# Second linear layer as single 512-column matmuls over a shared weight-and-expert ring, with expert loads, output stores and GpSimd bias work rescheduled

A Trainium2 kernel in raw Bass, reviewed for correctness before it was run.

## The reference

~~~python
import numpy as np
import jax
import jax.numpy as jnp
def _softmax(x, axis=-1):
    return jax.nn.softmax(x, axis=axis)
def _gelu(x):
    return jax.nn.gelu(x, approximate=True)
def _silu(x):
    return jax.nn.silu(x)
def _sigmoid(x):
    return jax.nn.sigmoid(x)
def _layernorm(x, axis=-1, eps=1e-05):
    m = jnp.mean(x, axis=axis, keepdims=True)
    v = jnp.var(x, axis=axis, keepdims=True)
    return (x - m) / jnp.sqrt(v + eps)
def _scatter_add(tgt, idx, src, axis=0):
    return tgt.at[idx].add(src)
def _segment_sum(src, seg, n):
    return jax.ops.segment_sum(src, seg, n)
kernel_name = 'mk_cond_resid_d2_seqx_r2_81a4c7'
def setup_inputs(seed: int=0):
    np.random.seed(seed)
    _w = jnp.asarray
    def _rec_inputs():
        import jax
        import jax.numpy as jnp
        _rk = jax.random.key(seed)
        x = -0.0003929 + 0.9999 * jax.random.normal(jax.random.fold_in(_rk, 1), (64, 128, 512), jnp.float32)
        _lenS = 128 - jax.random.randint(jax.random.fold_in(_rk, 7), (64,), 0, max(1, 128 // 4) + 1, jnp.int32)
        _lenS2 = 128 - jax.random.randint(jax.random.fold_in(_rk, 8), (64,), 0, max(1, 128 // 4) + 1, jnp.int32)
        itok_B_0_63 = jax.random.randint(jax.random.fold_in(_rk, 11), (64,), 0, 64, jnp.int32)
        itok_B_0_15 = jax.random.randint(jax.random.fold_in(_rk, 12), (64,), 0, 16, jnp.int32)
        return (x, itok_B_0_63, itok_B_0_15)
    x, itok_B_0_63, itok_B_0_15 = _rec_inputs()
    def _L0_cond_setup():
        import jax, jax.numpy as jnp
        import numpy as np
        NUM_CATEGORIES = 64
        INPUT_DIM = 512
        HIDDEN_DIM = 512
        B = 128
        S = 64
        key = jax.random.key(seed)
        kx, kc, kw = jax.random.split(key, 3)
        x = jax.random.normal(kx, (B, S, INPUT_DIM), dtype=jnp.float32)
        cat_ids = jax.random.randint(kc, (B,), 0, NUM_CATEGORIES, dtype=jnp.int32)
        W = 0.02 * jax.random.normal(kw, (NUM_CATEGORIES, INPUT_DIM, HIDDEN_DIM), dtype=jnp.float32)
        b = jnp.zeros((NUM_CATEGORIES, HIDDEN_DIM), dtype=jnp.float32)
        return {'x': x, 'cat_ids': cat_ids, 'W': W, 'b': b}
    _L0_cond_all = _L0_cond_setup()
    _L0_cond_in = {k: v for k, v in _L0_cond_all.items() if k in ('W', 'b')}
    del _L0_cond_all
    def _L1_cond_setup():
        import jax, jax.numpy as jnp
        import numpy as np
        B, N, DIM = (32, 512, 512)
        HID = 2048
        PART = 128
        OUT = 512
        SHARED = OUT - PART
        E = 16
        key = jax.random.key(seed)
        ks = jax.random.split(key, 8)
        s = 0.02
        return {'x': jax.random.normal(ks[0], (B, N, DIM), dtype=jnp.float32), 'indices': jax.random.randint(ks[1], (B,), 0, E, dtype=jnp.int64), 'fc1_w': jax.random.normal(ks[2], (HID, DIM), dtype=jnp.float32) * s, 'fc1_b': jnp.zeros((HID,), dtype=jnp.float32), 'fc2_w': jax.random.normal(ks[3], (SHARED, HID), dtype=jnp.float32) * s, 'fc2_b': jnp.zeros((SHARED,), dtype=jnp.float32), 'experts_w': jax.random.normal(ks[4], (E, PART, HID), dtype=jnp.float32) * s, 'experts_b': jnp.zeros((E, PART), dtype=jnp.float32)}
    _L1_cond_all = _L1_cond_setup()
    _L1_cond_in = {k: v for k, v in _L1_cond_all.items() if k in ('fc1_w', 'fc1_b', 'fc2_w', 'fc2_b', 'experts_w', 'experts_b')}
    del _L1_cond_all
    return {'x': x, 'itok_B_0_63': itok_B_0_63, 'itok_B_0_15': itok_B_0_15, 'L0_cond_W': _L0_cond_in['W'], 'L0_cond_b': _L0_cond_in['b'], 'L1_cond_fc1_w': _L1_cond_in['fc1_w'], 'L1_cond_fc1_b': _L1_cond_in['fc1_b'], 'L1_cond_fc2_w': _L1_cond_in['fc2_w'], 'L1_cond_fc2_b': _L1_cond_in['fc2_b'], 'L1_cond_experts_w': _L1_cond_in['experts_w'], 'L1_cond_experts_b': _L1_cond_in['experts_b']}
def reference(x, itok_B_0_63, itok_B_0_15, L0_cond_W, L0_cond_b, L1_cond_fc1_w, L1_cond_fc1_b, L1_cond_fc2_w, L1_cond_fc2_b, L1_cond_experts_w, L1_cond_experts_b):
    import jax
    import jax.numpy as jnp
    def _L0_cond_ref(x, cat_ids, W, b):
        import jax, jax.numpy as jnp
        import numpy as np
        NUM_CATEGORIES = 64
        INPUT_DIM = 512
        HIDDEN_DIM = 512
        B = 128
        S = 64
        selected_W = W[cat_ids]
        selected_b = b[cat_ids]
        out = jnp.einsum('bsd,bdh->bsh', x, selected_W) + selected_b[:, None, :]
        return out
    def _L1_cond_ref(x, indices, fc1_w, fc1_b, fc2_w, fc2_b, experts_w, experts_b):
        import jax, jax.numpy as jnp
        import numpy as np
        B, N, DIM = (32, 512, 512)
        HID = 2048
        PART = 128
        OUT = 512
        SHARED = OUT - PART
        E = 16
        h = jax.nn.gelu(jnp.einsum('bnd,hd->bnh', x, fc1_w) + fc1_b, approximate=False)
        shared = jnp.einsum('bnh,sh->bns', h, fc2_w) + fc2_b
        We = experts_w[indices]
        be = experts_b[indices]
        expert_x = jnp.einsum('bnh,bph->bnp', h, We) + be[:, None, :]
        return jnp.concatenate([shared, expert_x], axis=-1)
    x = x + _L0_cond_ref(x, itok_B_0_63, L0_cond_W, L0_cond_b)
    x = x + _L1_cond_ref(x, itok_B_0_15, L1_cond_fc1_w, L1_cond_fc1_b, L1_cond_fc2_w, L1_cond_fc2_b, L1_cond_experts_w, L1_cond_experts_b)
    return x
_drawn_inputs = setup_inputs
def setup_inputs(seed=0):
    import zlib
    import numpy as np
    out = dict(_drawn_inputs(seed))
    spreads = {'L0_cond_b': (0.0, 0.1),
     'L1_cond_fc1_b': (0.0, 0.1),
     'L1_cond_fc2_b': (0.0, 0.1),
     'L1_cond_experts_b': (0.0, 0.1)}
    factors = {}
    for name, (base, spread) in spreads.items():
        noise = np.random.default_rng([zlib.crc32(name.encode()), seed]).standard_normal(out[name].shape)
        drawn = base * np.exp(spread * noise) if base else spread * noise
        out[name] = jnp.asarray(drawn.astype(out[name].dtype))
    for name, factor in factors.items():
        out[name] = (out[name] * factor).astype(out[name].dtype)
    return out
~~~

## The kernel before

This version passed the check below.

~~~python
import concourse.bass as bass
from concourse import mybir
from contextlib import ExitStack
F32 = mybir.dt.float32
F32R = mybir.dt.float32r
I32 = mybir.dt.int32
ALU = mybir.AluOpType
ACT = mybir.ActivationFunctionType
P = 128
def build(nc, x, cat_ids, exp_ids, l0_w, l0_b, fc1_w, fc1_b, fc2_w, fc2_b, exp_w, exp_b, out):
    B, S, D = x.shape
    HID = fc1_w.shape[0]
    SHARED = fc2_w.shape[0]
    PART = exp_w.shape[1]
    assert S == P and PART == P and D == 4 * P and SHARED + PART == D
    GB = 4
    NG = B // GB
    KD = D // P
    NC = HID // P
    assert NC == GB * KD
    NS = SHARED // P
    NQ = HID // D
    PAIR = 2
    NP = NC // PAIR
    WSLOTS = 4
    NPREP = NC + NS * NQ
    ctx = ExitStack()
    with ctx:
        def sb(name, shape, dt=F32):
            return ctx.enter_context(nc.sbuf_tensor(name, shape, dt))
        def pb(name):
            return ctx.enter_context(nc.psum_tensor(name, [P, 512], F32))
        def sem(name):
            return ctx.enter_context(nc.semaphore(name))
        w1 = sb("w1", [P, 2, KD, HID], F32R)
        w2 = sb("w2", [P, 2, NC, SHARED], F32R)
        b1 = sb("b1", [P, NC])
        b1_rows = sb("b1_rows", [NC, P])
        b2_all = sb("b2_all", [P, SHARED])
        ident = sb("ident", [P, P])
        cats = sb("cats", [1, B], I32)
        exps = sb("exps", [1, B], I32)
        w_raw = sb("w_raw", [P, WSLOTS, D])
        w_split = sb("w_split", [P, 2, 2, D], F32R)
        x_raw = sb("x_raw", [P, 2, D])
        x_t = sb("x_t", [P, 2, KD, S], F32R)
        b0_all = sb("b0_all", [P, D])
        y = sb("y", [P, GB, D])
        y_t = sb("y_t", [P, 2, KD, GB, S], F32R)
        g_raw = sb("g_raw", [P, 2, GB * S])
        h = sb("h", [P, 2, 2, GB * S], F32R)
        e_raw = sb("e_raw", [P, 2, GB, PAIR * P])
        e = sb("e", [P, 2, 2, GB, PART], F32R)
        be_all = sb("be_all", [P, GB, PART])
        resid = sb("resid", [P, GB, D])
        ps_out = [pb(f"ps_out{b}") for b in range(GB)]
        ps_h = pb("ps_h")
        ps_y = pb("ps_y")
        ps_e = pb("ps_e")
        ps_t = pb("ps_t")
        consts_in = sem("consts_in")
        prep_in = [sem(f"prep_in{i}") for i in range(4)]
        w_in = [sem(f"w_in{i}") for i in range(WSLOTS)]
        x_in = [sem(f"x_in{i}") for i in range(2)]
        b0_in = sem("b0_in")
        be_in = sem("be_in")
        e_in = [sem(f"e_in{i}") for i in range(2)]
        out_stored = sem("out_stored")
        ident_zeroed = sem("ident_zeroed")
        ident_ready = sem("ident_ready")
        xb_ready = sem("xb_ready")
        resid_ready = sem("resid_ready")
        b1_turned = sem("b1_turned")
        prep_turned = sem("prep_turned")
        x_turned = sem("x_turned")
        y_turned = sem("y_turned")
        e_turned = sem("e_turned")
        l0_done = sem("l0_done")
        fc1_done = sem("fc1_done")
        fc2_done = sem("fc2_done")
        b1_ready = sem("b1_ready")
        prep_hi = sem("prep_hi")
        w_hi = sem("w_hi")
        x_hi = sem("x_hi")
        y_hi = sem("y_hi")
        e_hi = sem("e_hi")
        gelu_done = sem("gelu_done")
        prep_lo = sem("prep_lo")
        w_lo = sem("w_lo")
        x_lo = sem("x_lo")
        y_lo = sem("y_lo")
        e_lo = sem("e_lo")
        h_hi = sem("h_hi")
        h_lo = sem("h_lo")
        y_ready = sem("y_ready")
        out_ready = sem("out_ready")
        N_CONST = 5
        def after(eng, s, value):
            if not (isinstance(value, int) and value <= 0):
                eng.wait_ge(s, value)
        def prep_of_step(j):
            lo = NPREP * j // NC
            return range(lo, NPREP * (j + 1) // NC)
        def prep_raw(t):
            return e_raw[:, (t % 4) // 2, 2 * (t % 2):2 * (t % 2) + 2, :].rearrange("p b n -> p (b n)")
        def prep_bank(t):
            return ps_out[t % GB]
        def prep_dst(t, half):
            if t < NC:
                return w1[:, half, :, t * P:(t + 1) * P]
            s, q = (t - NC) // NQ, (t - NC) % NQ
            return w2[:, half, 4 * q:4 * q + 4, s * P:(s + 1) * P]
        def prep_src(t):
            if t < NC:
                return fc1_w[t * P:(t + 1) * P, :]
            s, q = (t - NC) // NQ, (t - NC) % NQ
            return fc2_w[s * P:(s + 1) * P, q * D:(q + 1) * D]
        def four(bank):
            return bank[:, :].rearrange("p (k n) -> p k n", k=4)
        def groups(eng, body):
            body(0, True)
            with eng.Fori(1, NG - 1) as g:
                body(g, True)
            body(NG - 1, False)
        block = ctx.enter_context(nc.Block())
        @block.sync
        def _(sp):
            def index(table, position, count):
                return sp.value_load(table[0:1, bass.ds(position, 1)], min_val=0, max_val=count - 1)
            def load_l0(G, b, k):
                if k == 0:
                    cat = index(cats, G * GB + b, l0_w.shape[0])
                    load_l0.cat = cat
                    after(sp, x_turned, G * GB + b - 1)
                    after(sp, xb_ready, G * GB + b - 1)
                    sp.dma_start(x_raw[:, b % 2, :], x[bass.ds(G * GB + b, 1), :, :].rearrange("o s d -> (o s) d"))\
                      .then_inc(x_in[b % 2], 16)
                    after(sp, xb_ready, G * GB + b)
                    sp.dma_start(b0_all[:, :], l0_b[bass.ds(cat, 1), :].to_broadcast([P, D])).then_inc(b0_in, 16)
                after(sp, w_lo, G * NC + b * KD + k - WSLOTS + 1)
                sp.dma_start(w_raw[:, k, :], l0_w[bass.ds(load_l0.cat, 1), k * P:(k + 1) * P, :]
                             .rearrange("o d n -> (o d) n")).then_inc(w_in[k], 16)
            def load_experts(g, pr, idx):
                after(sp, e_turned, g * NC + PAIR * (pr - 1))
                for b in range(GB):
                    sp.dma_start(e_raw[:, pr % 2, b, :], exp_w[bass.ds(idx[b], 1), :, pr * PAIR * P:(pr + 1) * PAIR * P]
                                 .rearrange("o p n -> (o p) n")).then_inc(e_in[pr % 2], 16)
            def load_expert_bias(G, idx):
                after(sp, resid_ready, G * GB)
                for b in range(GB):
                    sp.dma_start(be_all[:, b, :], exp_b[bass.ds(idx[b], 1), :].to_broadcast([P, PART]))\
                      .then_inc(be_in, 16)
            def store(g):
                for b in range(GB):
                    after(sp, out_ready, g * GB + b + 1)
                    sp.dma_start(out[bass.ds(g * GB + b, 1), :, :].rearrange("o s d -> (o s) d"), resid[:, b, :])\
                      .then_inc(out_stored, 16)
            sp.dma_start(cats[:, :], cat_ids.rearrange("(o n) -> o n", o=1)).then_inc(consts_in, 16)
            sp.dma_start(exps[:, :], exp_ids.rearrange("(o n) -> o n", o=1)).then_inc(consts_in, 16)
            sp.dma_start(b1_rows[:, :], fc1_b.rearrange("(c p) -> c p", p=P)).then_inc(consts_in, 16)
            sp.dma_start(b2_all[:, :], fc2_b.rearrange("(o n) -> o n", o=1).to_broadcast([P, SHARED]))\
              .then_inc(consts_in, 16)
            sp.wait_ge(consts_in, 16 * (N_CONST - 1))
            for j in range(NC):
                load_l0(0, j // KD, j % KD)
                for t in prep_of_step(j):
                    after(sp, prep_turned, t - 3)
                    sp.dma_start(prep_raw(t), prep_src(t)).then_inc(prep_in[t % 4], 16)
            sp.wait_ge(prep_turned, NPREP)
            def body(g, more):
                idx = [index(exps, g * GB + b, exp_w.shape[0]) for b in range(GB)]
                for c in range(NC):
                    if c == 0:
                        load_experts(g, 0, idx)
                        load_expert_bias(g, idx)
                    if c % PAIR == 0 and c // PAIR + 1 < NP:
                        load_experts(g, c // PAIR + 1, idx)
                    if more:
                        load_l0(g + 1, c // KD, c % KD)
                store(g)
            groups(sp, body)
            sp.wait_ge(out_stored, 16 * B)
        @block.gpsimd
        def _(pool):
            nc.gpsimd.memset(ident[:, :], 0.0).then_inc(ident_zeroed, 1)
            pool.wait_ge(ident_zeroed, 1)
            nc.gpsimd.affine_select(out=ident[:, :], in_=ident[:, :], compare_op=ALU.not_equal, fill=1.0,
                                    base=0, pattern=[[-1, P]], channel_multiplier=1).then_inc(ident_ready, 1)
            def add_b0(G, b):
                after(pool, x_in[b % 2], 16 * (G * (GB // 2) + b // 2 + 1))
                after(pool, b0_in, 16 * (G * GB + b + 1))
                after(pool, resid_ready, (G - 1) * GB + b + 1)
                nc.gpsimd.tensor_tensor(y[:, b, :], x_raw[:, b % 2, :], b0_all[:, :], ALU.add).then_inc(xb_ready, 1)
            def add_out_bias(G, b):
                after(pool, y_turned, G * GB + b + 1)
                after(pool, out_stored, G * GB * 16)
                if b == 0:
                    after(pool, be_in, (G + 1) * GB * 16)
                nc.gpsimd.tensor_tensor(resid[:, b, 0:SHARED], y[:, b, 0:SHARED], b2_all[:, :], ALU.add)
                nc.gpsimd.tensor_tensor(resid[:, b, SHARED:D], y[:, b, SHARED:D], be_all[:, b, :], ALU.add)\
                    .then_inc(resid_ready, 1)
            for b in range(GB):
                add_b0(0, b)
            pool.wait_ge(consts_in, 16 * (N_CONST - 1))
            def body(g, more):
                for b in range(GB):
                    add_out_bias(g, b)
                if more:
                    for b in range(GB):
                        add_b0(g + 1, b)
            groups(pool, body)
        @block.scalar
        def _(act):
            def w_high(G, j):
                after(act, w_in[j % WSLOTS], 16 * (G * (NC // WSLOTS) + j // WSLOTS + 1))
                after(act, l0_done, G * NC + j - 1)
                nc.scalar.copy(w_split[:, j % 2, 0, :], w_raw[:, j % WSLOTS, :]).then_inc(w_hi, 1)
            def x_high(G, b):
                after(act, x_turned, G * GB + b + 1)
                after(act, l0_done, G * NC + b * KD)
                nc.scalar.copy(x_t[:, 0, :, :], four(ps_t)).then_inc(x_hi, 1)
            def y_high(G, b):
                after(act, y_turned, G * GB + b + 1)
                nc.scalar.copy(y_t[:, 0, :, b, :], four(ps_t if b % 2 == 0 else ps_e)).then_inc(y_hi, 1)
            def e_high(g, c):
                after(act, e_turned, g * NC + c + 1)
                after(act, fc2_done, (g * NC + c - 1) * GB)
                nc.scalar.copy(e[:, c % 2, 0, :, :], ps_e[:, :].rearrange("p (b n) -> p b n", b=GB)).then_inc(e_hi, 1)
            def gelu(g, c):
                after(act, fc1_done, g * NC + c + 1)
                after(act, h_lo, g * NC + c - 1)
                nc.scalar.activation(g_raw[:, c % 2, :], ps_h[:, :], ACT.Gelu, bias=b1[:, c:c + 1])\
                    .then_inc(gelu_done, 1)
            act.wait_ge(b1_turned, 1)
            nc.scalar.copy(b1[:, :], ps_e[:, 0:NC]).then_inc(b1_ready, 1)
            for j in range(NC):
                if j % KD == 0:
                    x_high(0, j // KD)
                w_high(0, j)
                for t in prep_of_step(j):
                    act.wait_ge(prep_turned, t + 1)
                    nc.scalar.copy(prep_dst(t, 0), four(prep_bank(t))).then_inc(prep_hi, 1)
            for b in range(GB):
                y_high(0, b)
            act.wait_ge(b1_ready, 1)
            def body(g, more):
                for c in range(NC):
                    e_high(g, c)
                    if more:
                        if c % KD == 0:
                            x_high(g + 1, c // KD)
                        w_high(g + 1, c)
                    gelu(g, c)
                if more:
                    for b in range(GB):
                        y_high(g + 1, b)
            groups(act, body)
        @block.vector
        def _(dve):
            def minus(dst, whole, high):
                return nc.vector.tensor_tensor(dst, whole, high.bitcast(F32), ALU.subtract)
            def w_low(G, j):
                after(dve, w_hi, G * NC + j + 1)
                minus(w_split[:, j % 2, 1, :], w_raw[:, j % WSLOTS, :], w_split[:, j % 2, 0, :]).then_inc(w_lo, 1)
            def x_low(G, b):
                after(dve, x_hi, G * GB + b + 1)
                minus(x_t[:, 1, :, :], four(ps_t), x_t[:, 0, :, :]).then_inc(x_lo, 1)
            def y_low(G, b):
                after(dve, y_hi, G * GB + b + 1)
                minus(y_t[:, 1, :, b, :], four(ps_t if b % 2 == 0 else ps_e), y_t[:, 0, :, b, :]).then_inc(y_lo, 1)
            def y_sum(G, b):
                after(dve, l0_done, G * NC + (b + 1) * KD)
                after(dve, xb_ready, G * GB + b + 1)
                nc.vector.tensor_tensor(y[:, b, :], ps_y[:, :], y[:, b, :], ALU.add).then_inc(y_ready, 1)
            def e_low(g, c):
                after(dve, e_hi, g * NC + c + 1)
                minus(e[:, c % 2, 1, :, :], ps_e[:, :].rearrange("p (b n) -> p b n", b=GB), e[:, c % 2, 0, :, :])\
                    .then_inc(e_lo, 1)
            def h_high(g, c):
                after(dve, gelu_done, g * NC + c + 1)
                after(dve, fc2_done, (g * NC + c - 1) * GB)
                nc.vector.tensor_copy(h[:, c % 2, 0, :], g_raw[:, c % 2, :]).then_inc(h_hi, 1)
            def h_low(g, c):
                after(dve, h_hi, g * NC + c + 1)
                minus(h[:, c % 2, 1, :], g_raw[:, c % 2, :], h[:, c % 2, 0, :]).then_inc(h_lo, 1)
            def result(g, b):
                after(dve, fc2_done, (g * NC + NC - 1) * GB + b + 1)
                after(dve, resid_ready, g * GB + b + 1)
                nc.vector.tensor_tensor(resid[:, b, :], ps_out[b][:, :], resid[:, b, :], ALU.add).then_inc(out_ready, 1)
            for j in range(NC):
                if j % KD == 0:
                    x_low(0, j // KD)
                w_low(0, j)
                for t in prep_of_step(j):
                    dve.wait_ge(prep_hi, t + 1)
                    minus(prep_dst(t, 1), four(prep_bank(t)), prep_dst(t, 0)).then_inc(prep_lo, 1)
                if j % KD == KD - 1:
                    y_sum(0, j // KD)
            for b in range(GB):
                y_low(0, b)
            def body(g, more):
                for c in range(NC):
                    e_low(g, c)
                    if more:
                        if c % KD == 0:
                            x_low(g + 1, c // KD)
                        w_low(g + 1, c)
                    h_high(g, c)
                    if more and c % KD == KD - 1:
                        y_sum(g + 1, c // KD)
                    h_low(g, c)
                if more:
                    for b in range(GB):
                        y_low(g + 1, b)
                for b in range(GB):
                    result(g, b)
            groups(dve, body)
        @block.tensor
        def _(pe):
            def turn(bank, tiles):
                for n, tile in enumerate(tiles):
                    last = nc.tensor.transpose(bank[:, n * P:(n + 1) * P], tile, ident[:, :])
                return last
            def turn_x(G, b):
                after(pe, x_in[b % 2], 16 * (G * (GB // 2) + b // 2 + 1))
                if b == 0:
                    after(pe, y_lo, G * GB)
                after(pe, x_lo, G * GB + b)
                turn(ps_t, [x_raw[:, b % 2, k * P:(k + 1) * P] for k in range(KD)]).then_inc(x_turned, 1)
            def turn_y(G, b):
                after(pe, y_ready, G * GB + b + 1)
                if b == 0:
                    after(pe, x_lo, (G + 1) * GB)
                elif b == 1:
                    after(pe, e_lo, G * NC)
                else:
                    after(pe, y_lo, G * GB + b - 1)
                turn(ps_t if b % 2 == 0 else ps_e, [y[:, b, k * P:(k + 1) * P] for k in range(KD)])\
                    .then_inc(y_turned, 1)
            def turn_e(g, c):
                if c % PAIR == 0:
                    pr = c // PAIR
                    after(pe, e_in[pr % 2], 16 * GB * (g * (NP // 2) + pr // 2 + 1))
                if c == 0:
                    after(pe, y_lo, (g + 1) * GB)
                else:
                    after(pe, e_lo, g * NC + c)
                off = (c % PAIR) * P
                turn(ps_e, [e_raw[:, (c // PAIR) % 2, b, off:off + P] for b in range(GB)]).then_inc(e_turned, 1)
            def l0_slice(G, j):
                b, k = j // KD, j % KD
                if k == 0:
                    after(pe, x_lo, G * GB + b + 1)
                    after(pe, y_ready, G * GB + b)
                after(pe, w_lo, G * NC + j + 1)
                for n, (a, w) in enumerate(((0, 0), (0, 1), (1, 0))):
                    last = nc.tensor.matmul(ps_y[:, :], x_t[:, a, k, :], w_split[:, j % 2, w, :],
                                            start=(k == 0 and n == 0), stop=(k == KD - 1 and n == 2))
                last.then_inc(l0_done, 1)
            def fc1(g, c):
                if c == 0:
                    after(pe, y_lo, (g + 1) * GB)
                after(pe, gelu_done, g * NC + c)
                for k in range(KD):
                    for n, (a, w) in enumerate(((0, 0), (1, 0), (0, 1))):
                        last = nc.tensor.matmul(ps_h[:, :], w1[:, w, k, c * P:(c + 1) * P],
                                                y_t[:, a, k, :, :].rearrange("p b s -> p (b s)"),
                                                start=(k == 0 and n == 0), stop=(k == KD - 1 and n == 2))
                last.then_inc(fc1_done, 1)
            def fc2(g, c):
                after(pe, h_lo, g * NC + c + 1)
                after(pe, e_lo, g * NC + c + 1)
                for b in range(GB):
                    if c == 0:
                        after(pe, out_ready, (g - 1) * GB + b + 1)
                    for n, (a, w) in enumerate(((0, 0), (0, 1), (1, 0))):
                        left = h[:, c % 2, a, b * S:(b + 1) * S]
                        nc.tensor.matmul(ps_out[b][:, 0:SHARED], left, w2[:, w, c, :],
                                         start=(c == 0 and n == 0), stop=False, skip_group_check=True)
                        last = nc.tensor.matmul(ps_out[b][:, SHARED:D], left, e[:, c % 2, w, b, :],
                                                start=False, stop=(c == NC - 1 and n == 2), skip_group_check=True)
                    last.then_inc(fc2_done, 1)
            pe.wait_ge(ident_ready, 1)
            pe.wait_ge(consts_in, 16 * (N_CONST - 1))
            nc.tensor.transpose(ps_e[:, 0:NC], b1_rows[:, :], ident[0:NC, 0:NC]).then_inc(b1_turned, 1)
            for j in range(NC):
                if j % KD == 0:
                    turn_x(0, j // KD)
                for t in prep_of_step(j):
                    pe.wait_ge(prep_in[t % 4], 16 * (t // 4 + 1))
                    after(pe, prep_lo, t - 3)
                    turn(prep_bank(t), [prep_raw(t)[:, n * P:(n + 1) * P] for n in range(4)]).then_inc(prep_turned, 1)
                l0_slice(0, j)
            pe.wait_ge(b1_ready, 1)
            for b in range(GB):
                turn_y(0, b)
            pe.wait_ge(prep_lo, NPREP)
            def body(g, more):
                for c in range(NC):
                    turn_e(g, c)
                    if more and c % KD == 0:
                        turn_x(g + 1, c // KD)
                    fc1(g, c)
                    if more:
                        l0_slice(g + 1, c)
                    if more and c == NC - 1:
                        turn_y(g + 1, 0)
                        turn_y(g + 1, 1)
                    if c >= 1:
                        fc2(g, c - 1)
                    if more and c == NC - 1:
                        turn_y(g + 1, 2)
                        turn_y(g + 1, 3)
                fc2(g, NC - 1)
            groups(pe, body)
_INS = ["x", "itok_B_0_63", "itok_B_0_15", "L0_cond_W", "L0_cond_b", "L1_cond_fc1_w", "L1_cond_fc1_b",
        "L1_cond_fc2_w", "L1_cond_fc2_b", "L1_cond_experts_w", "L1_cond_experts_b"]
def kernel(**inputs):
    import numpy as np
    import concourse.bacc as bacc
    from concourse.bass_utils import run_bass_kernel_spmd
    nc = bacc.Bacc("TRN2", target_bir_lowering=False, num_devices=1)
    arrays, args = {}, []
    for name in _INS:
        a = np.ascontiguousarray(inputs[name])
        arrays[f"in_{name}"] = a
        args.append(nc.dram_tensor(f"in_{name}", a.shape, mybir.dt.from_np(a.dtype), kind="ExternalInput").ap())
    result = nc.dram_tensor("out_0", arrays["in_x"].shape, F32, kind="ExternalOutput").ap()
    build(nc, *args, result)
    r = run_bass_kernel_spmd(nc, [arrays], core_ids=[0])
    return r.results[0]["out_0"]
~~~

## The change

The change replaces the two matmuls per term of the second layer, 384 shared columns and 128 expert columns, with one 512-column matmul. Its moving operand is a two-piece access pattern over one tensor that holds `w2` and a small ring, and GpSimd copies the last 128 shared columns into the ring between the experts of two batch rows. Expert loads move from the SP queue to the Activation queue and are issued two pairs ahead. The store of a group moves into the next group's loop so that SP does not hold up the next loads, and GpSimd's adds are spread over the chunk loop.

~~~diff
--- before.py
+++ after.py
@@ -32,9 +32,13 @@
             return ctx.enter_context(nc.psum_tensor(name, [P, 512], F32))
         def sem(name):
             return ctx.enter_context(nc.semaphore(name))
         w1 = sb("w1", [P, 2, KD, HID], F32R)
-        w2 = sb("w2", [P, 2, NC, SHARED], F32R)
+        W2_SIZE = 2 * NC * SHARED
+        RING_SIZE = 2 * 2 * (GB // 2) * (3 * P)
+        w2e = sb("w2e", [P, W2_SIZE + RING_SIZE], F32R)
+        w2 = w2e[:, 0:W2_SIZE].rearrange("p (w c n) -> p w c n", w=2, c=NC)
+        ring = w2e[:, W2_SIZE:].rearrange("p (s w q v n) -> p s w q v n", s=2, w=2, q=GB // 2, v=3)
         b1 = sb("b1", [P, NC])
         b1_rows = sb("b1_rows", [NC, P])
         b2_all = sb("b2_all", [P, SHARED])
         ident = sb("ident", [P, P])
@@ -49,9 +53,8 @@
         y_t = sb("y_t", [P, 2, KD, GB, S], F32R)
         g_raw = sb("g_raw", [P, 2, GB * S])
         h = sb("h", [P, 2, 2, GB * S], F32R)
         e_raw = sb("e_raw", [P, 2, GB, PAIR * P])
-        e = sb("e", [P, 2, 2, GB, PART], F32R)
         be_all = sb("be_all", [P, GB, PART])
         resid = sb("resid", [P, GB, D])
         ps_out = [pb(f"ps_out{b}") for b in range(GB)]
         ps_h = pb("ps_h")
@@ -67,8 +70,9 @@
         e_in = [sem(f"e_in{i}") for i in range(2)]
         out_stored = sem("out_stored")
         ident_zeroed = sem("ident_zeroed")
         ident_ready = sem("ident_ready")
+        last_ready = sem("last_ready")
         xb_ready = sem("xb_ready")
         resid_ready = sem("resid_ready")
         b1_turned = sem("b1_turned")
         prep_turned = sem("prep_turned")
@@ -114,8 +118,16 @@
             if t < NC:
                 return fc1_w[t * P:(t + 1) * P, :]
             s, q = (t - NC) // NQ, (t - NC) % NQ
             return fc2_w[s * P:(s + 1) * P, q * D:(q + 1) * D]
+        def experts_of(slot, half):
+            return ring[:, slot, half, :, 0:3:2, :]
+        def fc2_columns(c, slot, half, b):
+            first = (half * NC + c) * SHARED
+            second = W2_SIZE + ((slot * 2 + half) * (GB // 2) + b // 2) * 3 * P + (b % 2) * P
+            return bass.AP(w2e, first, [[W2_SIZE + RING_SIZE, P], [second - first, 2], [1, 2 * P]])
+        def experts_in_bank():
+            return ps_e[:, :].rearrange("p (q v n) -> p q v n", q=GB // 2, v=2)
         def four(bank):
             return bank[:, :].rearrange("p (k n) -> p k n", k=4)
         def groups(eng, body):
             body(0, True)
@@ -139,13 +151,8 @@
                     sp.dma_start(b0_all[:, :], l0_b[bass.ds(cat, 1), :].to_broadcast([P, D])).then_inc(b0_in, 16)
                 after(sp, w_lo, G * NC + b * KD + k - WSLOTS + 1)
                 sp.dma_start(w_raw[:, k, :], l0_w[bass.ds(load_l0.cat, 1), k * P:(k + 1) * P, :]
                              .rearrange("o d n -> (o d) n")).then_inc(w_in[k], 16)
-            def load_experts(g, pr, idx):
-                after(sp, e_turned, g * NC + PAIR * (pr - 1))
-                for b in range(GB):
-                    sp.dma_start(e_raw[:, pr % 2, b, :], exp_w[bass.ds(idx[b], 1), :, pr * PAIR * P:(pr + 1) * PAIR * P]
-                                 .rearrange("o p n -> (o p) n")).then_inc(e_in[pr % 2], 16)
             def load_expert_bias(G, idx):
                 after(sp, resid_ready, G * GB)
                 for b in range(GB):
                     sp.dma_start(be_all[:, b, :], exp_b[bass.ds(idx[b], 1), :].to_broadcast([P, PART]))\
@@ -165,20 +172,18 @@
                 load_l0(0, j // KD, j % KD)
                 for t in prep_of_step(j):
                     after(sp, prep_turned, t - 3)
                     sp.dma_start(prep_raw(t), prep_src(t)).then_inc(prep_in[t % 4], 16)
-            sp.wait_ge(prep_turned, NPREP)
             def body(g, more):
                 idx = [index(exps, g * GB + b, exp_w.shape[0]) for b in range(GB)]
+                load_expert_bias(g, idx)
                 for c in range(NC):
-                    if c == 0:
-                        load_experts(g, 0, idx)
-                        load_expert_bias(g, idx)
-                    if c % PAIR == 0 and c // PAIR + 1 < NP:
-                        load_experts(g, c // PAIR + 1, idx)
                     if more:
                         load_l0(g + 1, c // KD, c % KD)
-                store(g)
+                    if c == WSLOTS + 1 and not (isinstance(g, int) and g == 0):
+                        store(g - 1)
+                if not more:
+                    store(g)
             groups(sp, body)
             sp.wait_ge(out_stored, 16 * B)
         @block.gpsimd
         def _(pool):
@@ -198,17 +203,24 @@
                     after(pool, be_in, (G + 1) * GB * 16)
                 nc.gpsimd.tensor_tensor(resid[:, b, 0:SHARED], y[:, b, 0:SHARED], b2_all[:, :], ALU.add)
                 nc.gpsimd.tensor_tensor(resid[:, b, SHARED:D], y[:, b, SHARED:D], be_all[:, b, :], ALU.add)\
                     .then_inc(resid_ready, 1)
+            def copy_last(g, c):
+                after(pool, fc2_done, (g * NC + c - 1) * GB)
+                nc.gpsimd.tensor_copy(ring[:, c % 2, :, :, 1, :],
+                                      w2[:, :, c, SHARED - P:].unsqueeze(2).to_broadcast([P, 2, GB // 2, P]))\
+                    .then_inc(last_ready, 1)
             for b in range(GB):
                 add_b0(0, b)
             pool.wait_ge(consts_in, 16 * (N_CONST - 1))
+            pool.wait_ge(prep_lo, NPREP)
             def body(g, more):
-                for b in range(GB):
-                    add_out_bias(g, b)
-                if more:
-                    for b in range(GB):
-                        add_b0(g + 1, b)
+                for c in range(NC):
+                    copy_last(g, c)
+                    if 3 <= c < 3 + GB:
+                        add_out_bias(g, c - 3)
+                    if more and c in (3, 5, 9, 13):
+                        add_b0(g + 1, c // KD)
             groups(pool, body)
         @block.scalar
         def _(act):
             def w_high(G, j):
@@ -224,9 +236,16 @@
                 nc.scalar.copy(y_t[:, 0, :, b, :], four(ps_t if b % 2 == 0 else ps_e)).then_inc(y_hi, 1)
             def e_high(g, c):
                 after(act, e_turned, g * NC + c + 1)
                 after(act, fc2_done, (g * NC + c - 1) * GB)
-                nc.scalar.copy(e[:, c % 2, 0, :, :], ps_e[:, :].rearrange("p (b n) -> p b n", b=GB)).then_inc(e_hi, 1)
+                nc.scalar.copy(experts_of(c % 2, 0), experts_in_bank()).then_inc(e_hi, 1)
+            def expert_indices(g):
+                return [act.value_load(exps[0:1, bass.ds(g * GB + b, 1)], min_val=0, max_val=exp_w.shape[0] - 1)
+                        for b in range(GB)]
+            def load_experts(pr, idx):
+                for b in range(GB):
+                    act.dma_start(e_raw[:, pr % 2, b, :], exp_w[bass.ds(idx[b], 1), :, pr * PAIR * P:(pr + 1) * PAIR * P]
+                                  .rearrange("o p n -> (o p) n")).then_inc(e_in[pr % 2], 16)
             def gelu(g, c):
                 after(act, fc1_done, g * NC + c + 1)
                 after(act, h_lo, g * NC + c - 1)
                 nc.scalar.activation(g_raw[:, c % 2, :], ps_h[:, :], ACT.Gelu, bias=b1[:, c:c + 1])\
@@ -239,14 +258,27 @@
                 w_high(0, j)
                 for t in prep_of_step(j):
                     act.wait_ge(prep_turned, t + 1)
                     nc.scalar.copy(prep_dst(t, 0), four(prep_bank(t))).then_inc(prep_hi, 1)
+            act.wait_ge(prep_turned, NPREP)
+            idx = expert_indices(0)
+            for pr in range(2):
+                load_experts(pr, idx)
             for b in range(GB):
                 y_high(0, b)
             act.wait_ge(b1_ready, 1)
             def body(g, more):
+                idx = expert_indices(g)
                 for c in range(NC):
                     e_high(g, c)
+                    if c % PAIR == PAIR - 1:
+                        pr = c // PAIR + 2
+                        if pr < NP:
+                            load_experts(pr, idx)
+                        elif more:
+                            if pr == NP:
+                                idx = expert_indices(g + 1)
+                            load_experts(pr - NP, idx)
                     if more:
                         if c % KD == 0:
                             x_high(g + 1, c // KD)
                         w_high(g + 1, c)
@@ -273,10 +305,9 @@
                 after(dve, xb_ready, G * GB + b + 1)
                 nc.vector.tensor_tensor(y[:, b, :], ps_y[:, :], y[:, b, :], ALU.add).then_inc(y_ready, 1)
             def e_low(g, c):
                 after(dve, e_hi, g * NC + c + 1)
-                minus(e[:, c % 2, 1, :, :], ps_e[:, :].rearrange("p (b n) -> p b n", b=GB), e[:, c % 2, 0, :, :])\
-                    .then_inc(e_lo, 1)
+                minus(experts_of(c % 2, 1), experts_in_bank(), experts_of(c % 2, 0)).then_inc(e_lo, 1)
             def h_high(g, c):
                 after(dve, gelu_done, g * NC + c + 1)
                 after(dve, fc2_done, (g * NC + c - 1) * GB)
                 nc.vector.tensor_copy(h[:, c % 2, 0, :], g_raw[:, c % 2, :]).then_inc(h_hi, 1)
@@ -285,9 +316,13 @@
                 minus(h[:, c % 2, 1, :], g_raw[:, c % 2, :], h[:, c % 2, 0, :]).then_inc(h_lo, 1)
             def result(g, b):
                 after(dve, fc2_done, (g * NC + NC - 1) * GB + b + 1)
                 after(dve, resid_ready, g * GB + b + 1)
-                nc.vector.tensor_tensor(resid[:, b, :], ps_out[b][:, :], resid[:, b, :], ALU.add).then_inc(out_ready, 1)
+                moves = [(0, 0, D)] if b % 2 else [(0, 0, 2 * P), (2 * P, 3 * P, P), (3 * P, 2 * P, P)]
+                for at, bank_at, n in moves:
+                    last = nc.vector.tensor_tensor(resid[:, b, at:at + n], ps_out[b][:, bank_at:bank_at + n],
+                                                   resid[:, b, at:at + n], ALU.add)
+                last.then_inc(out_ready, 1)
             for j in range(NC):
                 if j % KD == 0:
                     x_low(0, j // KD)
                 w_low(0, j)
@@ -369,17 +404,16 @@
                 last.then_inc(fc1_done, 1)
             def fc2(g, c):
                 after(pe, h_lo, g * NC + c + 1)
                 after(pe, e_lo, g * NC + c + 1)
+                after(pe, last_ready, g * NC + c + 1)
                 for b in range(GB):
                     if c == 0:
                         after(pe, out_ready, (g - 1) * GB + b + 1)
                     for n, (a, w) in enumerate(((0, 0), (0, 1), (1, 0))):
-                        left = h[:, c % 2, a, b * S:(b + 1) * S]
-                        nc.tensor.matmul(ps_out[b][:, 0:SHARED], left, w2[:, w, c, :],
-                                         start=(c == 0 and n == 0), stop=False, skip_group_check=True)
-                        last = nc.tensor.matmul(ps_out[b][:, SHARED:D], left, e[:, c % 2, w, b, :],
-                                                start=False, stop=(c == NC - 1 and n == 2), skip_group_check=True)
+                        last = nc.tensor.matmul(ps_out[b][:, :], h[:, c % 2, a, b * S:(b + 1) * S],
+                                                fc2_columns(c, c % 2, w, b),
+                                                start=(c == 0 and n == 0), stop=(c == NC - 1 and n == 2))
                     last.then_inc(fc2_done, 1)
             pe.wait_ge(ident_ready, 1)
             pe.wait_ge(consts_in, 16 * (N_CONST - 1))
             nc.tensor.transpose(ps_e[:, 0:NC], b1_rows[:, :], ident[0:NC, 0:NC]).then_inc(b1_turned, 1)
~~~

## The check

The check is the build for the chip, then a run in the instruction-level simulator with its race detector on. The run must end, and the outputs must be finite and agree with the reference within bounds. The ways it can end:

A. it passes
B. a data race: two accesses to the same memory (SBUF, PSUM or DRAM) that nothing orders, a PSUM bank conflict among them
C. a semaphore race: a wait that different increments can meet, or an increment or clear that is not ordered with a wait and can change what the wait sees
D. deadlock or hang: instructions wait on each other for ever, whether the build finds the cycle, the simulator stops, or the run times out
E. NaN or inf turns up in an output or on the way
F. wrong values: finite, but they differ from the reference by more than the check allows
G. a read of memory that was never written or still holds another tile's data, or an access out of bounds
H. the build refuses the kernel: no space, an operand or instruction that the hardware rules do not allow, or a check of the builder such as low-precision accumulation
I. the chip stops the program with an error

## The review, before the run

**Operand layout: sound.** `W2_SIZE` is 2·16·384 = 12288 and `RING_SIZE` is 3072. `fc2_columns` takes 256 columns of `w2[half, c]`, then 256 columns of a ring row `[v0, v1, v2]` starting at `(b % 2) * P`. Even b yields expert then last-shared columns, and odd b yields last-shared then expert. `moves` swaps the two blocks back for even b only, which matches. The step `second - first` stays below 15360, so it fits the 16-bit step field that the Trainium skill's SBUF page describes. The output is 512 fp32, exactly one bank.

**SBUF space: tight but fits.** The tensors sum to 212032 bytes per partition. With 224 KiB less the 16 KiB scratch there are about 208 KiB.

**Ring hazards: closed.**
- `copy_last` waits `fc2_done >= (g*NC + c - 1) * GB`, so step c-2, the last reader of that slot, has finished.
- `e_high` has the same wait, and `e_low` follows `e_hi`.
- `fc2` waits `e_lo` and the new `last_ready` at `g*NC + c + 1`.
- The expert writes touch v 0 and 2 while GpSimd writes v 1, so the bytes are disjoint.
- GpSimd reads `w2` only after `prep_lo` reaches NPREP.

**Expert loads: closed.** ACT issues pair pr+2 after `e_high(g, c)` with c odd. That call has waited `e_turned >= g*NC + c + 1`, so both transposes of pair pr are done. Each parity of `e_in` gains 64 per pair, four pairs per group, which matches PE's wait. The first two loads follow `act.wait_ge(prep_turned, NPREP)`, which replaces the SP wait. `exps` is ordered for ACT through `b1_turned`.

**PSUM, `be_all`, `y`: closed.** `start` is set once per bank per group. `be_all` is guarded by `resid_ready`. `add_b0` waits for the matching `resid_ready` before overwriting `y`.

**SP against GpSimd: the least trustworthy place.** Store(g-1) now sits in SP's body(g) under `if c == WSLOTS + 1`, that is c = 5, after the loads for c = 0..5.

Body(0) completes. `add_out_bias(0, 0)` has an `out_stored` value of 0, so `after` drops the wait. By the end of that group `xb_ready` reaches 8.

In body(1):
- SP at c = 4 calls `load_l0(2, 1, 0)`. Before refilling the single `b0_all` it runs `after(sp, xb_ready, G * GB + b)`, which is `xb_ready >= 9`.
- The ninth increment is `add_b0(2, 0)`. GpSimd issues it at c = 3 of body(1), after `add_out_bias(1, 0)` in program order.
- `add_out_bias(1, 0)` runs `after(pool, out_stored, G * GB * 16)`, which is `out_stored >= 64`.
- `out_stored` is incremented only in `store`. Store(0) is SP's step at c = 5 of body(1), behind the blocked c = 4 load.

SP therefore waits for GpSimd at `xb_ready >= 9`, and GpSimd waits for SP at `out_stored >= 64`. Nothing else increments either semaphore, so the cycle does not depend on timing. The other engines stop soon after: DVE's `y_sum(2, 0)` needs `xb_ready >= 9` and PE runs out of loaded weights.

The earlier version did not have this cycle, because `store(g)` came at the end of body(g), before any load of the next body. Issuing the store before the c = 4 load, or the `b = 0` `add_b0` before the wait on stored output, would break the cycle. The second option would also need `resid` and `y` separated, because `add_b0` waits for `resid_ready`.

**Other risks.** The builder could refuse the hand-built access pattern, the broadcast copy on GpSimd in float32r, or the allocation. A race detector that used bounding ranges could object to the interleaved ring writes in body(0). Numerics are unchanged: the same three split products with fp32 accumulation.

A 3%, B 4%, C 1%, D 85%, E 0.5%, F 1%, G 1%, H 4%, I 0.5%.

Forecast: D

## The result

The version deadlocked.

~~~text
DeadlockException: Deadlock detected!
simulate(): machine quiescent with 7 timeline(s) still parked — deadlock:
  core 0 I-2052: parked on SemWait { wait: SyncWait { sync_type: semaphore, id: 105, ant_name: Some("w_in0"), wait_mode: sem_ge_reg, wait_value: None, wait_reg: Some("Activation_tmp_2048") }, receive_overhead_ns: 4 }
  core 0 I-3060: parked on SemWait { wait: SyncWait { sync_type: semaphore, id: 119, ant_name: Some("xb_ready"), wait_mode: sem_ge_reg, wait_value: None, wait_reg: Some("DVE_tmp_2996") }, receive_overhead_ns: 7 }
  core 0 I-3062: parked on DeviceAcquire { device: Engine { engine: DVE, component: WAIT_STAGE }, role: OTHER, parts: DeviceParts { mask: 65535, mode: 0 } }
  core 0 I-3064: parked on DeviceAcquire { device: Engine { engine: DVE, component: WAIT_STAGE }, role: OTHER, parts: DeviceParts { mask: 65535, mode: 0 } }
  core 0 I-4619: parked on SemWait { wait: SyncWait { sync_type: semaphore, id: 138, ant_name: Some("x_lo"), wait_mode: sem_ge_reg, wait_value: None, wait_reg: Some("PE_tmp_4616") }, receive_overhead_ns: 12 }
  core 0 I-5813: parked on SemWait { wait: SyncWait { sync_type: semaphore, id: 119, ant_name: Some("xb_ready"), wait_mode: sem_ge_reg, wait_value: None, wait_reg: Some("SP_tmp_643") }, receive_overhead_ns: 0 }
  core 0 I-5851: parked on SemWait { wait: SyncWait { sync_type: semaphore, id: 115, ant_name: Some("out_stored"), wait_mode: sem_ge_reg, wait_value: None, wait_reg: Some("Pool_tmp_1048") }, receive_overhead_ns: 8 }
  Core 0: SP waits for PL, PL waits for SP.
  The program has branches, so an instruction said to be still to come may never run.
  Core 0: SP is stuck at I-5813 (FusedRegOps, just before kernel.py:151): xb_ready (Sem119) is 8 and must be >= 9. PL I-1073 (TensorTensor, kernel.py:198) would add 1, but comes 6 instructions after I-5851, where PL is stuck; 3 more instructions would add to it.
  Core 0: PL is stuck at I-5851 (FusedRegOps, just before kernel.py:204): out_stored (Sem115) is 0 and must be >= 64. SP I-697 (DMACopy, kernel.py:163) would add 16, but comes 10 instructions after I-5813, where SP is stuck; 11 more instructions would add to it.
  Core 0: DVE is stuck at I-3060 (TensorTensor, kernel.py:306): xb_ready (Sem119) is 8 and must be >= 9. PL I-1073 (TensorTensor, kernel.py:198) would add 1, but comes 6 instructions after I-5851, where PL is stuck; 3 more instructions would add to it.
[cut]
~~~

## The repair

A later version passed the same check. Against the failing version:

~~~diff
--- before.py
+++ after.py
@@ -71,7 +71,6 @@
         out_stored = sem("out_stored")
         ident_zeroed = sem("ident_zeroed")
         ident_ready = sem("ident_ready")
-        last_ready = sem("last_ready")
         xb_ready = sem("xb_ready")
         resid_ready = sem("resid_ready")
         b1_turned = sem("b1_turned")
@@ -96,6 +95,7 @@
         e_lo = sem("e_lo")
         h_hi = sem("h_hi")
         h_lo = sem("h_lo")
+        last_ready = sem("last_ready")
         y_ready = sem("y_ready")
         out_ready = sem("out_ready")
         N_CONST = 5
@@ -177,10 +177,10 @@
                 idx = [index(exps, g * GB + b, exp_w.shape[0]) for b in range(GB)]
                 load_expert_bias(g, idx)
                 for c in range(NC):
+                    if c == WSLOTS - 1 and not (isinstance(g, int) and g == 0):
+                        store(g - 1)
                     if more:
                         load_l0(g + 1, c // KD, c % KD)
-                    if c == WSLOTS + 1 and not (isinstance(g, int) and g == 0):
-                        store(g - 1)
                 if not more:
                     store(g)
             groups(sp, body)
@@ -204,18 +204,11 @@
                 nc.gpsimd.tensor_tensor(resid[:, b, 0:SHARED], y[:, b, 0:SHARED], b2_all[:, :], ALU.add)
                 nc.gpsimd.tensor_tensor(resid[:, b, SHARED:D], y[:, b, SHARED:D], be_all[:, b, :], ALU.add)\
                     .then_inc(resid_ready, 1)
-            def copy_last(g, c):
-                after(pool, fc2_done, (g * NC + c - 1) * GB)
-                nc.gpsimd.tensor_copy(ring[:, c % 2, :, :, 1, :],
-                                      w2[:, :, c, SHARED - P:].unsqueeze(2).to_broadcast([P, 2, GB // 2, P]))\
-                    .then_inc(last_ready, 1)
             for b in range(GB):
                 add_b0(0, b)
             pool.wait_ge(consts_in, 16 * (N_CONST - 1))
-            pool.wait_ge(prep_lo, NPREP)
             def body(g, more):
                 for c in range(NC):
-                    copy_last(g, c)
                     if 3 <= c < 3 + GB:
                         add_out_bias(g, c - 3)
                     if more and c in (3, 5, 9, 13):
@@ -307,6 +300,11 @@
             def e_low(g, c):
                 after(dve, e_hi, g * NC + c + 1)
                 minus(experts_of(c % 2, 1), experts_in_bank(), experts_of(c % 2, 0)).then_inc(e_lo, 1)
+            def copy_last(g, c):
+                after(dve, fc2_done, (g * NC + c - 1) * GB)
+                nc.vector.tensor_copy(ring[:, c % 2, :, :, 1, :],
+                                      w2[:, :, c, SHARED - P:].unsqueeze(2).to_broadcast([P, 2, GB // 2, P]))\
+                    .then_inc(last_ready, 1)
             def h_high(g, c):
                 after(dve, gelu_done, g * NC + c + 1)
                 after(dve, fc2_done, (g * NC + c - 1) * GB)
@@ -333,8 +331,10 @@
                     y_sum(0, j // KD)
             for b in range(GB):
                 y_low(0, b)
+            dve.wait_ge(prep_lo, NPREP)
             def body(g, more):
                 for c in range(NC):
+                    copy_last(g, c)
                     e_low(g, c)
                     if more:
                         if c % KD == 0:
~~~

## Which parts matter

Each of these was run through the same check:

- only the part of the repair at lines 99 to 99 (from `y_ready = sem("y_ready")`) of the failing version: was refused by the build ("AssertionError: semaphore name "last_ready" already allocated /   line 464, in kernel: build(nc, *args, result) /   line 99, in build: last_ready = sem("last_ready")")
- only the part of the repair at lines 180 to 183 (from `if more:`) of the failing version: passed the check
- only the part of the repair at lines 215 to 218 (from `pool.wait_ge(prep_lo, NPREP)`) of the failing version: deadlocked, as before
- only the part of the repair at lines 310 to 338 (from `def h_high(g, c):`) of the failing version: failed with a data race ("RaceCondition: Single-core race (core 0) / WRITE(w2e) without proper synchronization with prior op WRITE(w2e) which is Pool instruction #12, but this WRITE is only synchronized with Pool instructions through #11. / Prior Instruction I-955 :  PL TensorCopy wait:S[prep_lo]>=28 out=[dt.float32r@w2e_set+12416:[[15360, 128], [384, 4], [1, 128]]] in=[dt.float32r@w2e_set+256:[[15360, 128], [6144, 2], [0, 2], [1, 128]]]  update:S[last_ready]++1")

## Why

**The fault.** The change moves the store of a group from the end of its own SP `body` into the next one, to `if c == WSLOTS + 1`. With `WSLOTS = 4` that is c = 5, and the call stands after `load_l0`. GpSimd's adds now sit in the chunk loop, where `add_out_bias(g, 0)` at c = 3 comes just before `add_b0(g + 1, 0)`.

**Counts.** GpSimd issues four `add_b0` calls before its loop and four in body(0), so `xb_ready` reaches 8. SP's body(0) stores nothing, so `out_stored` is 0. The next trip is body(1).

- **SP in code order:** the loads for c = 0 to 3, then the c = 4 load, then the c = 5 load, then `store(0)`. At c = 4, `load_l0(2, 1, 0)` waits at `after(sp, xb_ready, G * GB + b)`, which is 2·4 + 1 = 9.
- **GpSimd in code order:** `add_out_bias(1, 0)`, then `add_b0(2, 0)`. The first waits at `after(pool, out_stored, G * GB * 16)`, which is 64. The second would raise `xb_ready` to 9.

SP's waiting load precedes the store that GpSimd needs. GpSimd's waiting add precedes the increment that SP needs. Neither semaphore has another incrementer, so engine timing cannot break the cycle.

The tool reports these numbers: `xb_ready (Sem119) is 8 and must be >= 9` just before line 151, the `b0_all` load, and `out_stored (Sem115) is 0 and must be >= 64` just before line 204. It places each missing increment later on the other stuck engine and concludes `SP waits for PL, PL waits for SP`.

The other engines follow. DVE waits for the same `xb_ready >= 9`, which is `y_sum(2, 0)` by the count. ACT is parked on `w_in0`, which SP fills. PE is parked on `x_lo`, which DVE raises.

**What removes it.** The part at lines 180 to 183 passed the check alone. It puts `store(g - 1)` at `c == WSLOTS - 1`, c = 3, ahead of that step's `load_l0`.

In body(1), SP then reaches `store(0)` having waited only on work of the earlier groups: for example `xb_ready >= 8` at c = 0 and `w_lo` up to 31 at c = 2. The store waits for `out_ready`, raised by DVE at the end of its body(0); SP has already issued its loads for that trip, and ACT's expert loads for it do not wait for this store. GpSimd gets its 64, runs `add_b0(2, 0)`, and SP's c = 4 wait is met. Later trips repeat this one group on. The cycle is removed, and every wait that protects data stays, so this is a cure.

**What is unrelated.** That passing run kept `copy_last` on GpSimd, so the following are not needed:

- **Moving `copy_last` and its `prep_lo` wait to DVE.** The DVE part alone failed with a data race, because GpSimd's copy still wrote the same bytes. Offset 12416 is 12288 + 128, the middle block of a ring row.
- **The part at lines 215 to 218**, which deletes GpSimd's `prep_lo` wait and its call of `copy_last`. Alone it was reported as `deadlocked, as before`. Its message is not printed. By the code it removes the only increments of `last_ready`, so PE could not pass `fc2`. It is weak evidence about the SP–GpSimd cycle.
- **Moving `last_ready = sem("last_ready")`.** Added alone it was refused as a duplicate name, which tells nothing about the fault.

**Not settled.** A store at c = 4 ahead of the load should also work by the counts (not run). So might reordering GpSimd's adds with `y` kept separate (not run). No run shows why the copy was moved to DVE, or whether it is faster.

## On a chip

A chip would hang too: the Trainium skill's overview page says engines run their own instruction streams and synchronize only through semaphores, and its "Debugging Trainium Hangs" page lists unsatisfiable semaphore waits as a cause of hangs. The code gives each of the two semaphores no other incrementer, so the execute would be expected to end in a timeout. No chip run is shown.

## The review in hindsight

The review chose D and named the cycle that the tool reports, with the same values on both sides. The deciding step was to place each wait against the increment it needs within its own engine's order: "Store(0) is SP's step at c = 5 of body(1), behind the blocked c = 4 load", together with `add_out_bias(1, 0)` standing before `add_b0(2, 0)` on GpSimd. Starting at body(1) mattered, because in body(0) the `out_stored` wait has value 0 and is dropped.

Its proposal to issue the store before the c = 4 load is the kind of change that passed alone, at c = 3.

One side remark was inexact: "PE runs out of loaded weights". PE is parked on `x_lo`, and ACT is the engine parked on a weight load, `w_in0`. The code shows the order: at the start of a batch row `l0_slice` waits for `x_lo` before `w_lo`, and the DVE work that raises `x_lo` stands behind the blocked `y_sum`. This did not affect the forecast.

The listed risks about the access pattern, the GpSimd broadcast copy and the allocation were closed by the run with only the store moved, which kept all three and passed.

## What to carry to other kernels

When a store or load is moved later in one engine's program, list every wait that now stands ahead of it, and ask whether the engine that must satisfy that wait is itself waiting, directly or through another engine, for the moved instruction. Do the count at least on the first trip in which every wait of the suspected cycle has a positive value; here body(0) ran freely and body(1) locked. A part of a repair that moves work to another engine must also remove the old copy: with both writers present the run above failed with a data race.
